# A change to a kernel

A Trainium2 kernel in raw Bass. Each change is traced through the code before it is run; then its result is given, and at the end why.

## The inputs

From the reference program:

~~~python
kernel_name = 'mk_adaln_d1_jaxref_r2_60d3a0'
~~~

The reference program's inputs, by name, type and shape:

~~~text
L0_attn_hidden_states: float32 [1, 8192, 512]
L0_attn_Wq: float32 [512, 512]
L0_attn_bq: float32 [512]
L0_attn_Wk: float32 [512, 512]
L0_attn_bk: float32 [512]
L0_attn_Wv: float32 [512, 512]
L0_attn_bv: float32 [512]
L0_attn_Wo: float32 [512, 512]
L0_attn_bo: float32 [512]
L0_ffn_Wv: float32 [512, 512]
L0_ffn_bv: float32 [512]
L0_ffn_Wg: float32 [8, 512]
L0_ffn_bg: float32 [8]
L0_ffn_Wp: float32 [8, 8, 512]
L0_ffn_alpha: float32 []
L0_ffn_g_r: float32 [8]
L0_ffn_b_r: float32 [8]
L0_ffn_g_c: float32 [8]
L0_ffn_b_c: float32 [8]
L0_ffn_W1: float32 [8, 32, 512]
L0_ffn_b1: float32 [8, 32]
L0_ffn_W2: float32 [8, 512, 32]
L0_ffn_b2: float32 [8, 512]
L0_c: float32 [1, 512]
L0_wmod: float32 [512, 3072]
~~~

## The kernel

This version passes the check below. Parts that the changes do not touch are left out, as marked.

~~~python
from contextlib import ExitStack
import concourse.bass as bass
from concourse import mybir
ALU = mybir.AluOpType
ACT = mybir.ActivationFunctionType
AX = mybir.AxisListType
F32 = mybir.dt.float32
F32R = mybir.dt.float32r
P = 128
D = 512
KB = D // P
HEADS = 16
DH = D // HEADS
# ... lines 14 to 18 left out
C = HID + PV + E
# ... lines 20 to 32 left out
def f32(ap):
    return ap.bitcast(F32)
# ... lines 35 to 55 left out
def build(nc, x, Wq, bq, Wk, bk, Wv, bv, Wo, bo, fWv, fbv, Wg, bg, Wp, alpha, g_r, b_r, g_c, b_c,
# ... lines 57 to 67 left out
    with ctx:
        def sb(name, shape, dt=F32, stack=ctx):
            return stack.enter_context(nc.sbuf_tensor(name, shape, dt))
        def sem(name):
            return ctx.enter_context(nc.semaphore(name))
        ps = ctx.enter_context(nc.psum_tensor("ps", [P, 8, D], F32))
        ident = sb("ident", [P, P])
# ... lines 75 to 77 left out
        half = sb("half", [P, 2 * E])
        raw_v = sb("raw_v", [P, KB, D])
        bo_ga = sb("bo_ga", [P, D])
        bvp_col = sb("bvp_col", [P, KB])
# ... lines 82 to 87 stand in the diff
        wvT = sb("wvT", [P, KB, D])
        woT = raw_v
        sb_col = sb("sb_col", [P, KB])
        cb1_col = sb("cb1_col", [P, KB])
        small = sb("small", [P, 2])
        qf = sb("qf", [P, 2, D])
        out_t = qf
        xin = sb("xin", [P, 2, D])
        stats = sb("stats", [P, 2, 6])
        mv = sb("mv", [P, 2, 2])
        veps = sb("veps", [P, 2])
        rstd = sb("rstd", [P, 2])
        xn = sb("xn", [P, 2, D])
# ... lines 101 to 108 stand in the diff
        v_lo = sb("v_lo", [P, KB, D], F32R)
        c_hi = sb("c_hi", [P, KB, C], F32R)
        c_lo = sb("c_lo", [P, KB, C], F32R)
        w2_hi = sb("w2_hi", [P, 2, D], F32R)
# ... lines 113 to 128 left out
        wtmp = sb("wtmp", [P, 2, D], F32, early)
        catT = sb("catT", [P, KB, CG * DH], F32, early)
        acc_c = sb("acc_c", [P, C], F32, early)
        wq_hi = sb("wq_hi", [P, KB, D], F32R, early)
        wq_lo = sb("wq_lo", [P, KB, D], F32R, early)
        wk_hi = sb("wk_hi", [P, KB, D], F32R, early)
        wk_lo = sb("wk_lo", [P, KB, D], F32R, early)
        bk_row = sb("bk_row", [P, D], F32, early)
        bq_row = sb("bq_row", [P, D], F32, early)
        xn_hi = sb("xn_hi", [P, 2, D], F32R, early)
        xn_lo = sb("xn_lo", [P, 2, D], F32R, early)
        zk = sb("zk", [P, 2, D], F32, early)
        xq = sb("xq", [P, 2, D], F32, early)
# ... lines 142 to 199 left out
        outer = x1[:, 5 * D:6 * D].rearrange("p (b n) -> p b n", n=P)
        late.close()
        c_in = sem("c_in")
# ... lines 203 to 214 stand in the diff
        v_in = sem("v_in")
        o_in = sem("o_in")
        fv_in = sem("fv_in")
# ... lines 218 to 223 left out
        pool_step = sem("pool_step")
        dve_const = sem("dve_const")
        dve_step = sem("dve_step")
# ... lines 227 to 232 stand in the diff
        mt_dve = sem("mt_dve")
        mt_act = sem("mt_act")
        kvm_done = sem("kvm_done")
# ... lines 236 to 239 left out
        prep_hi = sem("prep_hi")
        prep_taken = sem("prep_taken")
# ... lines 242 to 248 left out
        xn_done = sem("xn_done")
        xnh_done = sem("xnh_done")
        xnl_done = sem("xnl_done")
        xTb_done = sem("xTb_done")
        xTh_done = sem("xTh_done")
        xTl_done = sem("xTl_done")
# ... lines 255 to 332 left out
        bank_xT = ps[:, 4, :]
        bank_k, bank_q = ps[:, 6, :], ps[:, 7, :]
        bank_qaT, bank_x2T = ps[:, 4, :], ps[:, 5, :]
        def bank_y(h):
            return ps[:, h, :]
        def bank_o(h):
            return ps[:, 2 + 4 * h, :]
        def bank_f(h):
# ... lines 341 to 346 stand in the diff
        BANK["bq"] = 3
        IN_LOOP = len(JOBS)
        JOBS += ["ks", "kv", "g0", "g1", "g2", "g3"]
        BANK.update(zip(JOBS[IN_LOOP:], (5, 6, 0, 1, 2, 3)))
        JOB = {j: n for n, j in enumerate([j for j in JOBS if j[0] != "o" and j[:2] != "w2"])}
        SUMMED = {j: n for n, j in enumerate([j for step_jobs in PREP.values() for j in step_jobs
# ... lines 353 to 355 left out
        TAKE = {j: n for n, j in enumerate([j for j in JOBS if j not in SUMMED])}
        def bank(j):
            return ps[:, BANK[j], :]
        def bank_free(eng, j):
            before = [k for k in JOBS[:JOBS.index(j)] if BANK[k] == BANK[j]]
            if before and before[-1] in TAKE:
                eng.wait_ge(prep_taken, TAKE[before[-1]] + 1)
# ... lines 363 to 365 left out
                   + [j for j in JOBS if j[:2] in ("fv", "w2") or j[0] == "u"] + ["g0", "g1", "g2", "g3"])
        HI = {j: n for n, j in enumerate(HI_JOBS)}
        TMP_JOBS = [j for j in HI_JOBS if j[0] in "fw"]
# ... lines 369 to 375 stand in the diff
            return slice(DH * i, DH * (i + 1))
        def slab(raw, b):
            return raw.rearrange("p (g j f) -> p g j f", j=KB, f=DH)[:, :, b, :]
        def groups(row):
            return row.rearrange("p (g t) -> p g t", t=DH)
        def quarters(row):
# ... lines 382 to 387 stand in the diff
            sp.dma_start(c_col[:, 0, :], c.rearrange("a (p b) -> p (a b)", p=P)).then_inc(c_in, 16)
            sp.dma_start(xin[:, 0, :], xt[rows(0), :]).then_inc(x_in[0], 16)
            wm = wmod.rearrange("(p b) (v n) -> p b v n", p=P, n=D)
# ... lines 391 to 407 stand in the diff
                    v = MOD2_LOADS[i]
                    sp.wait_ge(prep_psum, JOB["sa"] + 1)
                    if v >= 2:
                        sp.wait_ge(mod2_done, KB * (v - 1))
                    sp.dma_start(wm_in[:, v % 2, :, :], wm[:, :, v + 2, :]).then_inc(wmv_in[v], 16)
                if i == T:
                    sp.wait_ge(xn_done, T)
# ... lines 415 to 420 left out
                if i == 3:
                    sp.wait_ge(rows_cleared, 2)
                    for n, src in enumerate((bv, fbv)):
                        for q in range(KB):
                            sp.dma_start(col_in[DH * q:DH * q + 1, n, :],
                                         src.rearrange("(a n) -> a n", a=1)[:, q * P:(q + 1) * P]).then_inc(rows_in, 16)
                    for row, src in ((bo_ga, bo), (fbv_row, fbv)):
                        row_load(row[:], src, rows_in)
                if i in (4, 5, 7, 8):
                    n = (4, 5, 7, 8).index(i)
                    cols = slice(n * P, (n + 1) * P)
                    sp.dma_start(raw_cat[quarter(n), 0:E, :], W1[:, :, cols].rearrange("e i f -> i e f")).then_inc(cat_in, 16)
                    sp.dma_start(raw_cat[quarter(n), E:E + PV // DH, :],
                                 Wp[:, :, cols].rearrange("(g e) q f -> (e q) g f", g=PV // DH)).then_inc(cat_in, 16)
                    sp.dma_start(raw_cat[DH * n:DH * n + E, CG - 1, :], Wg[:, cols]).then_inc(cat_in, 16)
# ... lines 436 to 438 left out
                if i in (14, 15):
                    sp.dma_start(raw_w2[:, i - 14, :],
                                 W2[4 * (i - 14):4 * (i - 13), :, :].rearrange("e (t g) i -> (e t) (g i)", t=DH)).then_inc(w2_in, 16)
                if i == 16:
                    sp.dma_start(bcat[:, 0:HID], b1.rearrange("(a e) i -> a (e i)", a=1).to_broadcast([P, HID])).then_inc(w2_in, 16)
# ... lines 444 to 446 left out
                    sp.dma_start(al[:, 0:1], alpha.to_broadcast([P, 1])).then_inc(w2_in, 16)
# ... lines 448 to 458 left out
            def bx_load(j):
                sp.dma_start(xin[:], xt[pair_rows(j), :].rearrange("(h p) d -> p h d", p=P)).then_inc(bx_in, 16)
            def q_load(j):
                wait_count(sp, q_back, 64 * j)
                for i in range(KB):
                    sp.dma_start(q_of(j)[DH * i:DH * (i + 1), :].rearrange("p (n f) -> p n f", f=P),
                                 q_dram[pair_rows(j), i * P:(i + 1) * P].rearrange("(n t) f -> t n f", t=DH)).then_inc(q_back, 16)
            def step(i, s):
                if live(i + 2, T) and not (isinstance(i, int) and i < 0):
                    sp.wait_ge(xn_done, i + 3)
                    sp.dma_start(xn_dram[rows(i + 2), :], xn[:, s, :]).then_inc(xn_out[s], 16)
                if live(i + 4, T):
                    wait_count(sp, xn_done, i + 3)
                    sp.dma_start(xin[:, s, :], xt[rows(i + 4), :]).then_inc(x_in[s], 16)
# ... lines 473 to 475 left out
                if live(i + 2, T) and not (isinstance(i, int) and i < 0):
                    sp.wait_ge(xn_out[s], bounced(i + 2, s))
                    sp.wait_ge(xTb_done, i + 1)
                    for c4 in range(KB):
                        sp.dma_start(xq[DH * c4:DH * (c4 + 1), s, :].rearrange("p (g f) -> p g f", f=P),
                                     xn_dram[rows(i + 2), c4 * P:(c4 + 1) * P].rearrange("(g t) f -> t g f", t=DH)).then_inc(xq_in[s], 16)
# ... lines 482 to 502 left out
        def _(pool):
            steps = [0]
            def link(ins):
                steps[0] += 1
                ins.then_inc(pool_step, 1)
                pool.wait_ge(pool_step, steps[0])
            link(nc.gpsimd.memset(ident[:], 0.0))
            nc.gpsimd.affine_select(out=ident[:], in_=ident[:], compare_op=ALU.not_equal, fill=1.0,
                                    base=0, pattern=[[-1, P]], channel_multiplier=1).then_inc(pool_const, 1)
            link(nc.gpsimd.memset(headmask[:], 1.0))
            hm = headmask[:].rearrange("p (g d) -> p g d", d=DH)
            link(nc.gpsimd.affine_select(out=hm, in_=hm, compare_op=ALU.is_ge, fill=0.0, base=0,
                                         pattern=[[-DH, P // DH], [0, DH]], channel_multiplier=1))
            nc.gpsimd.affine_select(out=hm, in_=hm, compare_op=ALU.is_ge, fill=0.0, base=DH - 1,
                                    pattern=[[DH, P // DH], [0, DH]], channel_multiplier=-1).then_inc(pool_const, 1)
            nc.gpsimd.memset(col_in[:], 0.0).then_inc(rows_cleared, 1)
            nc.gpsimd.memset(raw_cat[:, CG - 1, :], 0.0).then_inc(rows_cleared, 1)
# ... lines 520 to 528 stand in the diff
                                            ALU.pow).then_inc(rstd_done, 1)
                if live(i, T):
                    pool.wait_ge(kf_done, i + 1)
                    wait_count(pool, ks_done, i)
                    nc.gpsimd.tensor_tensor(ks_acc[:], ks_acc[:], kf[:, s, :], ALU.add).then_inc(ks_done, 1)
# ... lines 534 to 541 stand in the diff
                wait_count(pool, x1_done, 2 * j)
                nc.gpsimd.tensor_tensor(xb[:], xin[:], bo_ga[:].unsqueeze(1).to_broadcast([P, 2, D]),
                                        ALU.add).then_inc(xb_done, 1)
            pool.wait_ge(weights_ready, 1)
# ... lines 546 to 554 left out
            def q_times_ks(j):
                pool.wait_ge(q_back, 64 * (j + 1))
                wait_count(pool, den_done, j)
                nc.gpsimd.tensor_tensor(qks[:].rearrange("p h (g f) -> p (h g) f", f=P),
                                        q_of(j).rearrange("p (n f) -> p n f", f=P),
                                        ks_q[:].unsqueeze(1).to_broadcast([P, 2 * KB, P]),
# ... lines 561 to 566 left out
            def row_scale(j):
                pool.wait_ge(bveps_done, j + 1)
                wait_count(pool, x2_done, 2 * j)
                nc.gpsimd.tensor_tensor(rstd[:], veps[:], neg_half[:, 0:2], ALU.pow).then_inc(brstd_done, 1)
                pool.wait_ge(brstd_done, j + 1)
                nc.gpsimd.tensor_tensor(shift[:], neg_mean[:], rstd[:], ALU.mult).then_inc(shift_done, 1)
# ... lines 573 to 591 left out
        def _(act):
            act.wait_ge(c_in, 16)
            nc.scalar.activation(c_col[:, 1, :], c_col[:, 0, :], ACT.Exp, scale=-1.0).then_inc(c_exp, 1)
            def hi_scaled(j, dst, col):
                act.wait_ge(prep_psum, JOB[j] + 1)
                nc.scalar.activation(dst, bank(j)[:, 0:dst.shape[1]], ACT.Copy, scale=col).then_inc(prep_hi, 1)
            def hi_tmp(j, dst):
                act.wait_ge(prep_tmp, TMP[j] + 1)
                nc.scalar.copy(dst, wtmp[:, TMP[j] % 2, :]).then_inc(prep_hi, 1)
            def prepare(i, n):
                for j in prep_job(i, n):
                    b = int(j[-1]) if j[-1].isdigit() else 0
                    if j in ("ga", "gb"):
                        act.wait_ge(prep_psum, JOB[j] + 1)
                        nc.scalar.copy(wtmp[:, 1, :], bank(j)).then_inc(prep_taken, 1)
# ... lines 607 to 612 left out
                    elif j == "bc":
                        act.wait_ge(w2_in, 16 * SMALL_LOADS)
                        nc.scalar.activation(al[:, 1:2], al[:, 0:1], ACT.Exp, scale=-1.0).then_inc(al_exp, 1)
            def xT_high(i, s):
                act.wait_ge(xTb_done, i + 2)
                wait_count(act, xTl_done, i)
                wait_count(act, q_psum, i)
                nc.scalar.copy(xT_hi[:, 1 - s, :], bank_xT).then_inc(xTh_done, 1)
            def xn_high(i, s):
# ... lines 622 to 637 stand in the diff
                if live(i - 1, T):
                    act.wait_ge(zq_done, i)
                    wait_count(act, qf_done, i - 2)
                    nc.scalar.activation(exp_q[:, 1 - s, :], zq[:, 1 - s, :], ACT.Relu, scale=-1.0).then_inc(rq_done, 1)
                    act.wait_ge(rq_done, i)
                    nc.scalar.activation(exp_q[:, 1 - s, :], exp_q[:, 1 - s, :], ACT.Exp, scale=-1.0).then_inc(eq_done, 1)
                prepare(i, 0)
                if live(i, T):
                    act.wait_ge(zk_done, i + 1)
                    wait_count(act, kf_done, i - 1)
                    nc.scalar.activation(exp_k[:, s, :], zk[:, s, :], ACT.Relu, scale=-1.0).then_inc(rk_done, 1)
                    act.wait_ge(rk_done, i + 1)
                    nc.scalar.activation(exp_k[:, s, :], exp_k[:, s, :], ACT.Exp, scale=-1.0).then_inc(ek_done, 1)
# ... lines 651 to 655 left out
                    nc.scalar.copy(k_hi[:, s, :], kf[:, s, :]).then_inc(kh_done, 1)
# ... lines 657 to 663 left out
            for b in (2, 3):
                nc.scalar.activation(mt[b].rearrange("p (j i d) -> p i j d", i=KB, j=KB),
                                     ps[:, b, :].rearrange("p (i j d) -> p i j d", i=KB, j=KB), ACT.Copy,
                                     scale=ca4_col[:, b:b + 1]).then_inc(mt_act, 1)
            for b in range(KB):
                act.wait_ge(prep_psum, JOB[f"g{b}"] + 1)
                nc.scalar.copy(g_hi[:, b, :], bank(f"g{b}")).then_inc(prep_hi, 1)
            def x2T_high(j, h):
# ... lines 672 to 674 left out
                nc.scalar.copy(xT_hi[:, h, :], bank_x2T).then_inc(x2Th_done, 1)
            def qT_high(j, h):
# ... lines 677 to 680 left out
                nc.scalar.copy(qT_hi[:, h, :], qTf[:, h, :]).then_inc(qTh_done, 1)
            def den_plus_eps(j):
                act.wait_ge(den_done, j + 1)
                wait_count(act, zr_done, j)
                nc.scalar.activation(den_eps[:], den[:], ACT.Copy, bias=1e-6).then_inc(deneps_done, 1)
            def aT_high(j, h):
# ... lines 687 to 692 left out
                nc.scalar.copy(aT_hi[:, h, :], bank_qaT[:, 0:2 * P]).then_inc(aTh_done, 1)
            def functions(j):
                act.wait_ge(zf_done, 2 * j + 2)
                wait_count(act, c2_done, j)
                nc.scalar.activation(sq[:], zf[:, :, HID:HID + PV], ACT.Square, scale=PD ** -0.5).then_inc(sq_done, 1)
                wait_count(act, hz_done, j)
                nc.scalar.activation(th[:], zf[:, :, 0:HID], ACT.Tanh, scale=0.5).then_inc(th_done, 1)
# ... lines 700 to 703 left out
            def deviations(j, h):
# ... lines 705 to 707 left out
                nc.scalar.activation(neg_mean[:, h:h + 1], row_sum[:, h:h + 1], ACT.Copy,
                                     scale=-1.0 / D).then_inc(neg_mean_done, 1)
# ... lines 710 to 713 left out
            def variances_eps(j):
                act.wait_ge(sq_sum_done, 2 * j + 2)
                wait_count(act, brstd_done, j)
                nc.scalar.activation(veps[:], sq_sum[:], ACT.Copy, bias=EPS, scale=1.0 / D).then_inc(bveps_done, 1)
            def normalised(j, h):
                act.wait_ge(shift_done, j + 1)
                nc.scalar.activation(xn[:, h, :], x1_of(j, h), ACT.Identity, bias=shift[:, h:h + 1],
                                     scale=rstd[:, h:h + 1]).then_inc(x2_done, 1)
# ... lines 722 to 750 left out
        def _(dve):
            steps = [0]
            def link(ins):
                steps[0] += 1
                ins.then_inc(dve_step, 1)
                dve.wait_ge(dve_step, steps[0])
# ... lines 757 to 760 left out
            def statistics(i, s):
                dve.wait_ge(x_in[s], landed(i, s))
                nc.vector.bn_stats(stats[:, s, :], xin[:, s, :]).then_inc(stats_done, 1)
                dve.wait_ge(stats_done, i + 1)
            def mean_var(i, s):
                nc.vector.bn_aggr(mv[:, s, :], stats[:, s, :]).then_inc(mv_done, 1)
            def var_eps(i, s):
                dve.wait_ge(mv_done, i + 1)
                nc.vector.tensor_scalar(veps[:, s:s + 1], mv[:, s, 1:2], EPS, None, ALU.add).then_inc(veps_done, 1)
            def normed(i, s):
                dve.wait_ge(rstd_done, i + 1)
                if isinstance(i, int) and i <= 3:
                    wait_count(dve, xTb_done, i - 1)
                else:
# ... lines 775 to 781 stand in the diff
                dve.wait_ge(xTl_done, i)
                nc.vector.transpose(bank_xT.rearrange("p (j g t) -> p g j t", j=KB, g=KB),
                                    xq[:, s, :].rearrange("p (g j f) -> p g j f", g=KB, j=KB)).then_inc(xTb_done, 1)
            def xT_low(i, s):
                dve.wait_ge(xTh_done, i + 1)
                wait_count(dve, q_psum, i - 1)
                nc.vector.tensor_tensor(xT_lo[:, s, :], bank_xT, f32(xT_hi[:, s, :]), ALU.subtract).then_inc(xTl_done, 1)
# ... lines 789 to 792 left out
            link(nc.vector.tensor_scalar(c_col[:, 2, :], c_col[:, 1, :], 1.0, None, ALU.add))
            link(nc.vector.reciprocal(c_col[:, 1, :], c_col[:, 2, :]))
            nc.vector.tensor_tensor(c_col[:, 2, :], c_col[:, 0, :], c_col[:, 1, :], ALU.mult).then_inc(silu_done, 1)
            def full(j):
                dve.wait_ge(prep_psum, JOB[j] + 1)
            def taken_by(ins, j):
                ins.then_inc(prep_taken, 1)
                dve.wait_ge(prep_taken, TAKE[j] + 1)
            accs = [0]
            def accumulate(acc, src, col, first):
                if accs[0]:
                    dve.wait_ge(acc_step, accs[0])
                if first:
                    ins = nc.vector.tensor_scalar(acc, src, col, None, ALU.mult)
                else:
                    ins = nc.vector.scalar_tensor_tensor(out=acc, in0=src, scalar=col, in1=acc, op0=ALU.mult, op1=ALU.add)
                ins.then_inc(acc_step, 1)
                accs[0] += 1
            normed(0, 0)
            def low(j, src, col, hi, lo):
# ... lines 813 to 843 stand in the diff
                dve.wait_ge(wmv_in[v], 16)
                if b == 0:
                    ins = nc.vector.tensor_scalar(mod2[:, v, :], wm_in[:, v % 2, b, :], c_col[:, 2, b:b + 1], None, ALU.mult)
                else:
                    dve.wait_ge(mod2_done, KB * v + b)
                    ins = nc.vector.scalar_tensor_tensor(out=mod2[:, v, :], in0=wm_in[:, v % 2, b, :],
                                                         scalar=c_col[:, 2, b:b + 1], in1=mod2[:, v, :],
                                                         op0=ALU.mult, op1=ALU.add)
                ins.then_inc(mod2_done, 1)
            def gate(j, v):
                dve.wait_ge(prep_taken, TAKE[j] + 1)
                g, sign = wtmp[:, 1, :], wtmp[:, 0, :]
                link(nc.vector.tensor_scalar(sign, g, 0.0, 2.0, ALU.is_ge, ALU.mult))
                link(nc.vector.tensor_scalar(sign, sign, 1.0, None, ALU.subtract))
                link(nc.vector.tensor_tensor(g, g, sign, ALU.mult))
                link(nc.vector.scalar_tensor_tensor(out=mod2[:, v, :], in0=g, scalar=0.25,
                                                    in1=sign, op0=ALU.max, op1=ALU.mult))
            def scaled(i):
                for j in prep_job(i, 1):
                    if j in TMP:
# ... lines 864 to 866 left out
                        else:
                            bank_free(dve, j)
                            dve.wait_ge(w2_in, 16 * SMALL_LOADS)
                            nc.vector.transpose(bank(j).rearrange("p (t g) -> p g t", t=DH),
                                                groups(raw_w2[:, int(j[-1]), :])).then_inc(w_turned, 1)
# ... lines 872 to 874 left out
            def tmp_low(j, lo, hi):
                dve.wait_ge(prep_tmp, TMP[j] + 1)
                dve.wait_ge(prep_hi, HI[j] + 1)
                return nc.vector.tensor_tensor(lo, wtmp[:, TMP[j] % 2, :], f32(hi), ALU.subtract)
            LOGITS = slice(HID + PV, C)
            def prepare(i, n):
                for j in prep_job(i, n):
# ... lines 882 to 890 left out
                    if j[:3] == "cat":
                        dve.wait_ge(cat_in, 16 * 3 * KB)
                        nc.vector.transpose(groups(catT[:, b, :]),
                                            raw_cat[:].rearrange("p g (j f) -> p g j f", f=DH)[:, :, b, :]).then_inc(w_turned, 1)
# ... lines 895 to 897 left out
                        nc.vector.tensor_scalar(catT[:, b, LOGITS], catT[:, b, LOGITS], small[:, 1:2], None,
                                                ALU.subtract).then_inc(cat_done, 1)
# ... lines 900 to 907 left out
                    if j[0] == "o":
                        bank_free(dve, j)
                        dve.wait_ge(o_in, 16 * KB)
                        nc.vector.transpose(groups(bank(j)), slab(raw_o[:], b)).then_inc(w_turned, 1)
# ... lines 912 to 922 left out
                    elif j == "sb":
                        nc.vector.tensor_copy(sb_col[:], bank(j)[:, 0:KB])
                        taken_by(nc.vector.tensor_scalar(cb1_col[:], bank(j)[:, KB:2 * KB], 1.0, None, ALU.add), j)
                    elif j[:2] == "fv":
                        tmp_low(j, v_lo[:, b, :], v_hi[:, b, :])
                        accumulate(acc_fv[:], bank(j), sb_col[:, b:b + 1], b == 0)
                    elif j[0] == "u":
                        low(j, bank(j)[:, 0:C], cb1_col[:, b:b + 1], c_hi[:, b, :], c_lo[:, b, :])
                        accumulate(acc_c[:], bank(j)[:, 0:C], sb_col[:, b:b + 1], False)
                    elif j == "bc":
                        dve.wait_ge(w2_in, 16 * SMALL_LOADS)
                        link(nc.vector.memset(bcat[:, HID:HID + PV], 0.0))
                        link(nc.vector.tensor_reduce(small[:, 0:1], bcat[:, LOGITS], AX.X, ALU.add))
                        link(nc.vector.tensor_scalar(small[:, 1:2], small[:, 0:1], 1.0 / E, None, ALU.mult))
                        link(nc.vector.tensor_scalar(bcat[:, LOGITS], bcat[:, LOGITS], small[:, 1:2], None, ALU.subtract))
                        taken_by(nc.vector.tensor_tensor(bf_row[:], bank(j)[:, 0:C], bcat[:], ALU.add), j)
                    elif j == "bfv":
                        taken_by(nc.vector.tensor_tensor(b2raw[:], bank(j), b2raw[:], ALU.add), j)
                        link(nc.vector.tensor_tensor(b2raw[:], b2raw[:], gb, ALU.mult))
                        for h in range(2):
                            hi, lo = slice(64 * h, 64 * h + 2 * E), slice(64 * h + 32, 64 * h + 32 + E)
# ... lines 944 to 949 stand in the diff
            def b2_and_value_bias():
                dve.wait_ge(w2_in, 16 * SMALL_LOADS)
                dve.wait_ge(mod2_done, 4 * KB)
                nc.vector.memset(f32(b2st[:]), 0.0)
                link(nc.vector.tensor_tensor(b2raw[:], b2raw[:], fbv_row[:], ALU.add))
            def router_constants():
                dve.wait_ge(al_exp, 1)
                link(nc.vector.tensor_scalar(al[:, 2:3], al[:, 1:2], 1.0, None, ALU.add))
                link(nc.vector.reciprocal(al[:, 3:4], al[:, 2:3]))
                link(nc.vector.tensor_scalar(rt[:, 2, :], rt[:, 2, :], al[:, 3:4], None, ALU.mult))
                link(nc.vector.scalar_tensor_tensor(out=rt[:, 4, :], in0=rt[:, 3, :], scalar=al[:, 3:4], in1=rt[:, 0, :],
                                                    op0=ALU.mult, op1=ALU.add))
                nc.vector.tensor_copy(small[:, 0:1], bf_row[:, 0:1]).then_inc(weights_ready, 1)
            def step(i, s):
                if live(i - 1, T):
                    dve.wait_ge(q_psum, i)
                    wait_count(dve, q_out[1 - s], landed(i - 1, 1 - s) - 16)
                    nc.vector.tensor_tensor(zq[:, 1 - s, :], bank_q, bq_row[:], ALU.add).then_inc(zq_done, 1)
# ... lines 968 to 973 left out
                if live(i - 1, T):
                    dve.wait_ge(eq_done, i)
                    nc.vector.scalar_tensor_tensor(out=qf[:, 1 - s, :], in0=zq[:, 1 - s, :], scalar=0.0,
                                                   in1=exp_q[:, 1 - s, :], op0=ALU.max, op1=ALU.add).then_inc(qf_done, 1)
                if live(i, T):
# ... lines 979 to 981 left out
                    nc.vector.tensor_tensor(zk[:, s, :], bank_k, bk_row[:], ALU.add).then_inc(zk_done, 1)
                if early_turn:
                    for b in range(KB):
                        low_q(b)
                    xT_low(i + 1, 1 - s)
                prepare(i, 0)
                if ahead:
                    normed(i + 2, s)
                if live(i + 1, T) and not early_turn:
                    turned_x(i + 1, 1 - s)
                if live(i, T):
                    dve.wait_ge(ek_done, i + 1)
                    nc.vector.scalar_tensor_tensor(out=kf[:, s, :], in0=zk[:, s, :], scalar=0.0,
                                                   in1=exp_k[:, s, :], op0=ALU.max, op1=ALU.add).then_inc(kf_done, 1)
                    scaled(i)
                    if live(i + 1, T) and not early_turn:
                        xT_low(i + 1, 1 - s)
                    dve.wait_ge(kf_done, i + 1)
                    dve.wait_ge(kh_done, i + 1)
                    wait_count(dve, m_done, i - 1)
                    nc.vector.tensor_tensor(k_lo[:, s, :], kf[:, s, :], f32(k_hi[:, s, :]), ALU.subtract).then_inc(kl_done, 1)
# ... lines 1003 to 1008 stand in the diff
                    b2_and_value_bias()
                if isinstance(i, int) and i == PREP_STEPS - 1:
                    router_constants()
# ... lines 1012 to 1015 left out
            for b in (0, 1):
                nc.vector.tensor_scalar(mt[b].rearrange("p (j i d) -> p i j d", i=KB, j=KB),
                                        ps[:, b, :].rearrange("p (i j d) -> p i j d", i=KB, j=KB),
                                        ca4_col[:, b:b + 1], None, ALU.mult).then_inc(mt_dve, 1)
            full("ks")
            nc.vector.tensor_copy(ks_row[:], bank("ks")).then_inc(ks_row_done, 1)
            for i in range(KB):
                quad = slice(DH * i, DH * (i + 1))
                nc.vector.tensor_copy(ks_q[quad, :], bank("ks")[quad, i * P:(i + 1) * P]).then_inc(ksq_done, 1)
            dve.wait_ge(ks_row_done, 1)
            heads = headmask[:].rearrange("p (i d) -> p i d", d=DH)
            for b in range(KB):
                last = nc.vector.scalar_tensor_tensor(out=outer[:, b, :].rearrange("p (i d) -> p i d", d=DH),
# ... lines 1029 to 1034 left out
            def denominators(j):
                dve.wait_ge(qks_done, j + 1)
                wait_count(dve, deneps_done, j)
                nc.vector.tensor_reduce(den[:].rearrange("p h n -> p (h n)"), qks[:].rearrange("p h (n d) -> p (h n) d", d=DH),
                                        AX.X, ALU.add).then_inc(den_done, 1)
# ... lines 1040 to 1044 left out
            for b in (0, 2):
# ... lines 1046 to 1049 left out
                ins = nc.vector.tensor_tensor(kvm[:, pair, :], kvm[:, pair, :], outer[:, pair, :], ALU.add)
                ins.then_inc(kvm_done, 1)
            dve.wait_ge(kvm_done, 2)
            nc.vector.tensor_copy(small[:, 0:1], kvm[:, 0, 0:1]).then_inc(prep_taken, 1)
            denominators(0)
            dve.wait_ge(b_cleared, 3)
            for b in range(KB):
                j = f"g{b}"
                dve.wait_ge(prep_hi, HI[j] + 1)
                nc.vector.tensor_tensor(g_lo[:, b, :], bank(j), f32(g_hi[:, b, :]), ALU.subtract).then_inc(prep_taken, 1)
# ... lines 1060 to 1075 left out
            def x2T_low(j, h):
                t = 2 * j + h
                dve.wait_ge(x2Th_done, t + 1)
                nc.vector.tensor_tensor(xT_lo[:, h, :], bank_x2T, f32(xT_hi[:, h, :]), ALU.subtract).then_inc(x2Tl_done, 1)
            def qT_low(j, h):
                t = 2 * j + h
                dve.wait_ge(qTh_done, t + 1)
                nc.vector.tensor_tensor(qT_lo[:, h, :], qTf[:, h, :], f32(qT_hi[:, h, :]), ALU.subtract).then_inc(qTl_done, 1)
# ... lines 1084 to 1088 left out
            def aT_low(j, h):
                t = 2 * j + h
                dve.wait_ge(aTh_done, t + 1)
                nc.vector.tensor_tensor(aT_lo[:, h, :], bank_qaT[:, 0:2 * P], f32(aT_hi[:, h, :]),
                                        ALU.subtract).then_inc(aTl_done, 1)
            def biased(j, h):
# ... lines 1095 to 1097 left out
                nc.vector.tensor_tensor(zf[:, h, 0:C], bank_f(h), bf_row[:], ALU.add).then_inc(zf_done, 1)
            def probes(j):
                dve.wait_ge(sq_done, j + 1)
                wait_count(dve, cn_done, j)
                nc.vector.tensor_reduce(c2[:].rearrange("p h e -> p (h e)"), sq[:].rearrange("p h (e q) -> p (h e) q", q=PD),
                                        AX.X, ALU.add).then_inc(c2_done, 1)
            def finished(j, h):
# ... lines 1105 to 1109 left out
                nc.vector.tensor_tensor(out_t[:, h, :], bank_y(h),
                                        x1_of(j, h), ALU.add).then_inc(fin_done, 1)
# ... lines 1112 to 1130 left out
            def scores(j):
# ... lines 1132 to 1138 left out
                nc.vector.tensor_tensor(sx[:, :, 0:E], s3[:], bias_row.unsqueeze(1).to_broadcast([P, 2, E]),
                                        ALU.add).then_inc(sx_done, 1)
# ... lines 1141 to 1145 left out
                nc.vector.tensor_tensor(sm[:], sx[:, :, 0:E], over(m8[:, :, 0], [P, 2, E]), ALU.subtract).then_inc(sm_done, 1)
# ... lines 1147 to 1149 left out
            def weights(j):
# ... lines 1151 to 1155 left out
                nc.vector.tensor_reduce(wsum[:], wn[:], AX.X, ALU.add).then_inc(wsum_done, 1)
# ... lines 1157 to 1164 left out
                nc.vector.tensor_copy(ws_pair[:, :, :, 0:E].bitcast(F32R),
                                      wt[:].unsqueeze(2).to_broadcast([P, 2, 2, E])).then_inc(wth_done, 1)
# ... lines 1167 to 1171 left out
                nc.vector.tensor_tensor(ws_pair[:, :, 0, E:2 * E], wt[:], ws_pair[:, :, 0, 0:E],
                                        ALU.subtract).then_inc(aw_done, 1)
# ... lines 1174 to 1214 left out
        def _(pe):
            pe.wait_ge(dve_const, 1)
            pe.wait_ge(pool_const, 1)
            def three(dst, parts, start, stop, low_ready=None, n_low=0):
# ... lines 1219 to 1223 left out
                for n, (ah, al_, bh, bl) in enumerate(parts):
                    last = nc.tensor.matmul(dst, al_, bh, start=False, stop=stop and n == len(parts) - 1)
                return last
            def transposes(j, raw, fb):
                bank_free(pe, j)
                for n in range(KB):
                    last = nc.tensor.transpose(natural(bank(j))[:, :, n, :], raw[:, n, fb * P:(fb + 1) * P], ident[:])
                last.then_inc(prep_psum, 1)
            def sum_rows(j, acc):
                bank_free(pe, j)
                nc.tensor.matmul(bank(j)[:, 0:acc.shape[1]], ones[:], acc, start=True, stop=True).then_inc(prep_psum, 1)
            def warm_up(bank, n):
                for _ in range(n):
                    nc.tensor.matmul(ps[:, bank, 0:P], ones[:], ones[:], start=True, stop=True)
            warm_up(5, WARM_UP)
            def columns(j, col, parts):
                for b in range(KB):
                    for n, (part, pick) in enumerate(parts):
                        last = nc.tensor.matmul(bank(j)[:, col + b:col + b + 1], part[:, b * P:(b + 1) * P], pick,
                                                start=(n == 0), stop=(n == len(parts) - 1))
# ... lines 1244 to 1269 stand in the diff
            SUMS = {"ga": 0, "gb": 3}
            def prepare(i, n):
                for j in prep_job(i, n):
# ... lines 1273 to 1275 left out
                    if j == "bq":
                        pe.wait_ge(q_turned, KB)
                        bias_rows(j, q_turn)
# ... lines 1279 to 1293 left out
                    elif j[0] == "u":
                        pe.wait_ge(cat_done, KB)
                        bank_free(pe, j)
                        for d in range(KB):
                            last = nc.tensor.matmul(bank(j)[:, 0:C], raw_fv[:, d, b * P:(b + 1) * P], catT[:, d, 0:C],
                                                    start=(d == 0), stop=(d == KB - 1))
                        last.then_inc(prep_psum, 1)
# ... lines 1301 to 1306 left out
            def step(i, s):
                if live(i, T):
                    if isinstance(i, int) and i == 0:
                        pe.wait_ge(wlo_done, KB)
                    pe.wait_ge(xTh_done, i + 1)
                    wait_count(pe, zk_done, i)
                    three(bank_k, [(xT_hi[:, s, b * P:(b + 1) * P], xT_lo[:, s, b * P:(b + 1) * P],
# ... lines 1314 to 1319 stand in the diff
                    p = 1 - s
                    first = isinstance(i, int) and i == 1
# ... lines 1322 to 1327 stand in the diff
                        blk = slice(b * P, (b + 1) * P)
                        last = three(ps[:, b, :], [(xn_hi[:, p, blk], xn_lo[:, p, blk], k_hi[:, p, :], k_lo[:, p, :])],
                                     first, final)
                    last.then_inc(m_done, 1)
                prepare(i, 1)
                if live(i, T):
                    if isinstance(i, int) and i == 0:
                        pe.wait_ge(wlo_done, 2 * KB)
                    wait_count(pe, zq_done, i)
                    three(bank_q, [(xT_hi[:, s, b * P:(b + 1) * P], xT_lo[:, s, b * P:(b + 1) * P],
                                    wq_hi[:, b, :], wq_lo[:, b, :]) for b in range(KB)], True, True).then_inc(q_psum, 1)
# ... lines 1339 to 1342 left out
            for b in range(KB):
                blk = slice(b * P, (b + 1) * P)
                for f, ready, n in ((0, mt_dve, 1), (2, mt_act, 1), (1, mt_dve, 2), (3, mt_act, 2)):
                    pe.wait_ge(ready, n)
                    last = nc.tensor.matmul(bank("kv")[:, blk], wvT[:, f, blk], mt[f][:, blk], start=(f == 0), stop=(f == KB - 1))
            last.then_inc(prep_psum, 1)
            for b in range(KB):
                pe.wait_ge(kvm_done, b // 2 + 1)
                nc.tensor.matmul(bank(f"g{b}"), kvm[:, b, :], woT[:, b, :], start=True, stop=True).then_inc(prep_psum, 1)
# ... lines 1352 to 1378 left out
            def turn(dst, src, n):
                for b in range(n):
                    blk = slice(b * P, (b + 1) * P)
                    last = nc.tensor.transpose(dst[:, blk], src[:, blk], ident[:])
                return last
            def turn_hidden(j, h):
# ... lines 1385 to 1389 left out
                turn(bank_qaT, aw[:, h, :], 2).then_inc(aT_psum, 1)
            def turn_x2(j, h):
# ... lines 1392 to 1394 left out
                turn(bank_x2T, xn[:, h, :], KB).then_inc(x2T_psum, 1)
            def step_b(j):
                if isinstance(j, int) and j == 0:
                    pe.wait_ge(prep_taken, len(TAKE))
# ... lines 1399 to 1454 left out
~~~

## The check

Each version is built for the chip and then run in the instruction-level simulator with its race detector on. The run must end, and the outputs must be finite and agree with the reference within bounds. A version can fail by a data race, a semaphore race, a deadlock, NaN or inf, wrong values, a read of memory that it has not written, or a refusal by the build. The simulator fills memory that was never written with NaN and refuses most reads of bytes that still belong to an earlier tile.

## Change 1, to the kernel above

~~~diff
--- before.py
+++ after.py
@@ -82,6 +82,8 @@
         rt = sb("rt", [P, 5, E])
         al = sb("al", [P, 4])
         mod_turn = sb("mod_turn", [P, 2, P])
+        mod_turn4 = sb("mod_turn4", [P, 2, P])
+        ca1_col = sb("ca1_col", [P, KB])
         ca4_col = sb("ca4_col", [P, KB])
         ks_acc = sb("ks_acc", [P, D])
         c_col = sb("c_col", [P, 3, KB])
@@ -101,8 +103,8 @@
         xT_hi = sb("xT_hi", [P, 2, D], F32R)
         xT_lo = sb("xT_lo", [P, 2, D], F32R)
         first = ExitStack()
-        raw_k = sb("raw_k", [P, KB * D], F32, first)
-        raw_q = sb("raw_q", [P, KB * D], F32, first)
+        raw_k = sb("raw_k", [P, KB, D], F32, first)
+        raw_q = sb("raw_q", [P, KB, D], F32, first)
         wm_in = sb("wm_in", [P, 2, KB, D], F32, first)
         first.close()
         v_hi = sb("v_hi", [P, KB, D], F32R)
@@ -203,12 +205,15 @@
         wk_in = sem("wk_in")
         wq_in = sem("wq_in")
         silu_done = sem("silu_done")
+        k_psum_turned = sem("k_psum_turned")
+        q_psum_turned = sem("q_psum_turned")
         k_turned = sem("k_turned")
         q_turned = sem("q_turned")
         o_turned = sem("o_turned")
         bias_turned = sem("bias_turned")
         w_turned = sem("w_turned")
-        xp_done = sem("xp_done")
+        ca_done = sem("ca_done")
+        rows_kept = sem("rows_kept")
         wma_in = [sem(f"wma_in{b}") for b in range(KB)]
         wmv_in = [sem(f"wmv_in{v}") for v in range(4)]
         bias_in = sem("bias_in")
@@ -227,6 +232,7 @@
         c_exp = sem("c_exp")
         al_exp = sem("al_exp")
         mod2_done = sem("mod2_done")
+        mod4_turned = sem("mod4_turned")
         acc_step = sem("acc_step")
         wlo_done = sem("wlo_done")
         cat_done = sem("cat_done")
@@ -341,6 +347,7 @@
             return ps[:, 3 + 4 * h, 0:C]
         JOBS = ["sa", "bk"]
         BANK = {"sa": 0, "bk": 2}
+        K_BANK, Q_BANK = (5, 6, 7, 2), (3, 5, 7, 4)
         for step_jobs in PREP.values():
             JOBS += [j for j in step_jobs if j and j[0] != "v" and j[:3] != "cat"]
             BANK.update({j: 5 for j in step_jobs if j})
@@ -369,7 +376,8 @@
         TMP = {j: n for n, j in enumerate(TMP_JOBS)}
         k_turn = [exp_k[:, 0, :], exp_k[:, 1, :], zk[:, 0, :], zk[:, 1, :]]
         q_turn = [exp_q[:, 0, :], exp_q[:, 1, :], zq[:, 0, :], zq[:, 1, :]]
-        sa4_col = mod_turn[:, 0, :].rearrange("p (j t) -> p j t", t=DH)[:, :, 0]
+        sa1_col = mod_turn[:, 0, :].rearrange("p (j t) -> p j t", t=DH)[:, :, 0]
+        sa4_col = mod_turn4[:, 0, :].rearrange("p (j t) -> p j t", t=DH)[:, :, 0]
         fbv_col = col_turn[:, 1, :].rearrange("p (j t) -> p j t", t=DH)[:, :, 0]
         bv_col = col_turn[:, 0, :].rearrange("p (j t) -> p j t", t=DH)[:, :, 0]
         def quarter(i):
@@ -382,6 +390,10 @@
             return row.rearrange("p (j i d) -> p i j d", i=KB, j=KB)
         def natural(row):
             return row.rearrange("p (i j d) -> p i j d", i=KB, j=KB)
+        def moved(row, t):
+            return quarters(row) if t < 2 else row
+        def kept(row, t):
+            return natural(row) if t < 2 else row
         block = ctx.enter_context(nc.Block())
         @block.sync
         def _(sp):
@@ -391,17 +403,14 @@
             def quarter_load(raw, src, i, signal):
                 sp.dma_start(raw[quarter(i), :].rearrange("p (g f) -> p g f", f=P),
                              src[:, i * P:(i + 1) * P].rearrange("(g t) f -> t g f", t=DH)).then_inc(signal, 16)
-            def turned_load(raw, src, signal):
-                for i in range(KB):
-                    quarter_load(raw, src, i, signal)
             def row_load(row, src, signal):
                 sp.dma_start(row, src.rearrange("(a n) -> a n", a=1).to_broadcast([P, row.shape[1]])).then_inc(signal, 16)
-            turned_load(raw_k, Wk, wk_in)
+            sp.dma_start(raw_k[:], Wk.rearrange("(r p) f -> p r f", p=P)).then_inc(wk_in, 16)
             for b in range(KB):
                 sp.dma_start(wm_in[:, :, b, :], wm[:, b, 0:2, :]).then_inc(wma_in[b], 16)
+            sp.dma_start(raw_q[:], Wq.rearrange("(r p) f -> p r f", p=P)).then_inc(wq_in, 16)
             sp.dma_start(xin[:, 1, :], xt[rows(1), :]).then_inc(x_in[1], 16)
             row_load(bk_row[:], bk, bias_in)
-            turned_load(raw_q, Wq, wq_in)
             row_load(bq_row[:], bq, bias_in)
             def loads(i):
                 if i in MOD2_LOADS:
@@ -520,9 +529,6 @@
             link(nc.gpsimd.memset(ks_acc[:], 0.0))
             pool.wait_ge(dve_const, 1)
             def step(i, s):
-                if -1 <= i <= 0:
-                    pool.wait_ge(xn_done, i + 2)
-                    nc.gpsimd.tensor_copy(quarters(xq[:, 1 - s, :]), natural(xn[:, 1 - s, :])).then_inc(xp_done, 1)
                 if live(i + 2, T):
                     wait_count(pool, veps_done, i + 3)
                     nc.gpsimd.tensor_tensor(rstd[:, s:s + 1], veps[:, s:s + 1], neg_half[:, 0:1],
@@ -534,8 +540,8 @@
                 if live(i + 1, T):
                     pool.wait_ge(xnh_done, i + 2)
                     pool.wait_ge(xn_done, i + 2)
-                    nc.gpsimd.tensor_tensor(quarters(xn_lo[:, 1 - s, :]), natural(xn[:, 1 - s, :]),
-                                            quarters(f32(xn_hi[:, 1 - s, :])), ALU.subtract).then_inc(xnl_done, 1)
+                    nc.gpsimd.tensor_tensor(moved(xn_lo[:, 1 - s, :], i + 1), kept(xn[:, 1 - s, :], i + 1),
+                                            moved(f32(xn_hi[:, 1 - s, :]), i + 1), ALU.subtract).then_inc(xnl_done, 1)
             sweep_tiles(step, -2, T - 1)
             def biased_x(j):
                 pool.wait_ge(bx_in, 16 * (j + 1))
@@ -622,16 +628,26 @@
                 act.wait_ge(xn_done, i + 1)
                 wait_count(act, m_done, i - 1)
                 wait_count(act, xnl_done, i - 1)
-                nc.scalar.copy(quarters(xn_hi[:, s, :]), natural(xn[:, s, :])).then_inc(xnh_done, 1)
+                nc.scalar.copy(moved(xn_hi[:, s, :], i), kept(xn[:, s, :], i)).then_inc(xnh_done, 1)
+            def evacuate(banks, turn, b, raw_turned, done):
+                act.wait_ge(raw_turned, b + 1)
+                nc.scalar.copy(turn[b], ps[:, banks[b], :]).then_inc(done, 1)
             xT_high(-1, 1)
+            for b in range(KB):
+                evacuate(K_BANK, k_turn, b, k_psum_turned, k_turned)
             xn_high(0, 0)
-            act.wait_ge(prep_taken, TAKE["sa"] + 1)
+            act.wait_ge(ca_done, 1)
             for b in range(KB):
                 act.wait_ge(k_turned, b + 1)
-                nc.scalar.activation(wk_hi[:, b, :], k_turn[b], ACT.Copy, scale=ca4_col[:, b:b + 1]).then_inc(prep_hi, 1)
+                nc.scalar.activation(wk_hi[:, b, :], k_turn[b], ACT.Copy, scale=ca1_col[:, b:b + 1]).then_inc(prep_hi, 1)
+            for b in range(KB):
+                evacuate(Q_BANK, q_turn, b, q_psum_turned, q_turned)
             for b in range(KB):
                 act.wait_ge(q_turned, b + 1)
-                nc.scalar.activation(wq_hi[:, b, :], q_turn[b], ACT.Copy, scale=ca4_col[:, b:b + 1]).then_inc(prep_hi, 1)
+                nc.scalar.activation(wq_hi[:, b, :], q_turn[b], ACT.Copy, scale=ca1_col[:, b:b + 1]).then_inc(prep_hi, 1)
+            act.wait_ge(prep_taken, TAKE["sa"] + 1)
+            for n in range(2):
+                nc.scalar.copy(wtmp[:, n, :], ps[:, n, :]).then_inc(rows_kept, 1)
             def step(i, s):
                 if i == 0:
                     xT_high(i, s)
@@ -775,7 +791,8 @@
                     dve.wait_ge(xn_out[s], bounced(i - 2, s))
                 wait_count(dve, xnh_done, i - 1)
                 wait_count(dve, xnl_done, i - 1)
-                nc.vector.tensor_scalar(xn[:, s, :], xin[:, s, :], mv[:, s, 0:1], rstd[:, s:s + 1],
+                dst, src = (xn[:, s, :], xin[:, s, :]) if i < 2 else (quarters(xn[:, s, :]), natural(xin[:, s, :]))
+                nc.vector.tensor_scalar(dst, src, mv[:, s, 0:1], rstd[:, s:s + 1],
                                         ALU.subtract, ALU.mult).then_inc(xn_done, 1)
             def turned_x(i, s):
                 dve.wait_ge(xq_in[s], regrouped(i, s))
@@ -813,31 +830,30 @@
                 dve.wait_ge(prep_hi, HI[j] + 1)
                 return nc.vector.scalar_tensor_tensor(out=lo, in0=src, scalar=col, in1=f32(hi),
                                                       op0=ALU.mult, op1=ALU.subtract)
-            dve.wait_ge(wk_in, 16 * KB)
+            xT_low(0, 0)
+            full("sa")
+            for n in (1, 0):
+                for i in range(KB):
+                    last = nc.vector.transpose(groups(mod_turn[quarter(i), n, :]),
+                                               natural(ps[quarter(i), n, :])[:, :, i, :])
+                    last.then_inc(bias_turned, 1)
+                if n == 1:
+                    dve.wait_ge(bias_turned, KB)
+                    nc.vector.tensor_scalar(ca1_col[:], groups(mod_turn[:, 1, :])[:, :, 0], 1.0, None,
+                                            ALU.add).then_inc(ca_done, 1)
+            dve.wait_ge(bias_turned, 2 * KB)
+            taken_by(nc.vector.tensor_copy(small[:, 0:1], mod_turn[:, 0, 0:1]), "sa")
             for b in range(KB):
-                nc.vector.transpose(groups(k_turn[b]), slab(raw_k[:], b)).then_inc(k_turned, 1)
-            xT_low(0, 0)
+                low(f"k{b}", k_turn[b], ca1_col[:, b:b + 1], wk_hi[:, b, :], wk_lo[:, b, :]).then_inc(wlo_done, 1)
             statistics(1, 1)
             mean_var(1, 1)
             var_eps(1, 1)
-            full("sa")
-            for n in (1, 0):
-                for i in range(KB):
-                    nc.vector.transpose(mod_turn[quarter(i), n, :],
-                                        ps[quarter(i), n, i * P:(i + 1) * P]).then_inc(bias_turned, 1)
-            dve.wait_ge(bias_turned, 2 * KB)
-            taken_by(nc.vector.tensor_scalar(ca4_col[:], groups(mod_turn[:, 1, :])[:, :, 0], 1.0, None, ALU.add), "sa")
-            for b in range(KB):
-                low(f"k{b}", k_turn[b], ca4_col[:, b:b + 1], wk_hi[:, b, :], wk_lo[:, b, :]).then_inc(wlo_done, 1)
-            normed(1, 1)
             dve.wait_ge(bias_in, 32)
             full("bk")
             taken_by(nc.vector.tensor_tensor(bk_row[:], bank("bk"), bk_row[:], ALU.add), "bk")
-            dve.wait_ge(wq_in, 16 * KB)
-            for b in range(KB):
-                nc.vector.transpose(groups(q_turn[b]), slab(raw_q[:], b)).then_inc(q_turned, 1)
+            normed(1, 1)
             def low_q(b):
-                low(f"q{b}", q_turn[b], ca4_col[:, b:b + 1], wq_hi[:, b, :], wq_lo[:, b, :]).then_inc(wlo_done, 1)
+                low(f"q{b}", q_turn[b], ca1_col[:, b:b + 1], wq_hi[:, b, :], wq_lo[:, b, :]).then_inc(wlo_done, 1)
             GA, SB, CB, GB = range(4)
             ga, gb = mod2[:, GA, :], mod2[:, GB, :]
             def modulation(v, b):
@@ -944,6 +960,14 @@
                             nc.vector.tensor_copy(b2st[hi, h, :], b2raw[hi, :])
                             link(nc.vector.tensor_copy(b2st[lo, h, :], b2raw[lo, :]))
                             link(nc.vector.tensor_tensor(b2st[lo, h, :], b2raw[lo, :], f32(b2st[lo, h, :]), ALU.subtract))
+            def mod_columns(n):
+                dve.wait_ge(rows_kept, 2)
+                for i in range(KB):
+                    nc.vector.transpose(mod_turn4[quarter(i), n, :],
+                                        wtmp[quarter(i), n, i * P:(i + 1) * P]).then_inc(mod4_turned, 1)
+                dve.wait_ge(mod4_turned, KB * (2 - n))
+                if n == 1:
+                    link(nc.vector.tensor_scalar(ca4_col[:], groups(mod_turn4[:, 1, :])[:, :, 0], 1.0, None, ALU.add))
             def bias_columns():
                 dve.wait_ge(rows_in, 160)
                 link(nc.vector.transpose(col_turn[:].rearrange("p n f -> p (n f)"), col_in[:].rearrange("p n f -> p (n f)")))
@@ -1003,6 +1027,8 @@
                 if 1 <= i <= 4 * KB:
                     modulation((i - 1) // KB, (i - 1) % KB)
                 prepare(i, 1)
+                if i in (2, 4):
+                    mod_columns(1 if i == 2 else 0)
                 if i == 15:
                     bias_columns()
                 if i == 24:
@@ -1244,26 +1270,37 @@
                 return last
             all_rows = ones[:, 0:1]
             def turn_x(t, s):
-                pe.wait_ge(xp_done, t + 1)
+                pe.wait_ge(xn_done, t + 1)
                 wait_count(pe, xTl_done, t)
                 for b in range(KB):
-                    last = nc.tensor.transpose(bank_xT[:, b * P:(b + 1) * P], xq[:, s, b * P:(b + 1) * P], ident[:])
+                    last = nc.tensor.transpose(bank_xT[:, b * P:(b + 1) * P], xn[:, s, b * P:(b + 1) * P], ident[:])
                 last.then_inc(xTb_done, 1)
+            def turn_weight(raw, b, bank_of, done):
+                for n in range(KB):
+                    last = nc.tensor.transpose(ps[:, bank_of[b], n * P:(n + 1) * P], raw[:, n, b * P:(b + 1) * P], ident[:])
+                last.then_inc(done, 1)
             def bias_rows(j, turn):
                 bank_free(pe, j)
                 for b in range(KB):
-                    last = nc.tensor.matmul(bank(j), sa4_col[:, b:b + 1].to_broadcast([P, P]), turn[b],
+                    last = nc.tensor.matmul(bank(j), sa1_col[:, b:b + 1].to_broadcast([P, P]), turn[b],
                                             start=(b == 0), stop=(b == KB - 1))
                 last.then_inc(prep_psum, 1)
+            turn_x(0, 0)
+            pe.wait_ge(wk_in, 16)
+            for b in range(KB):
+                turn_weight(raw_k, b, K_BANK, k_psum_turned)
             pe.wait_ge(silu_done, 1)
             for b in range(KB):
                 pe.wait_ge(wma_in[b], 16)
                 for v in range(2):
                     last = nc.tensor.matmul(ps[:, v, :], c_col[:, 2, b:b + 1].to_broadcast([P, P]), wm_in[:, v, b, :],
                                             start=(b == 0), stop=(b == KB - 1))
-                if b == 0:
-                    turn_x(0, 0)
             last.then_inc(prep_psum, 1)
+            pe.wait_ge(wq_in, 16)
+            pe.wait_ge(k_turned, KB - 1)
+            pe.wait_ge(xTl_done, 1)
+            for b in range(KB):
+                turn_weight(raw_q, b, Q_BANK, q_psum_turned)
             pe.wait_ge(prep_taken, TAKE["sa"] + 1)
             pe.wait_ge(k_turned, KB)
             bias_rows("bk", k_turn)
@@ -1314,6 +1351,7 @@
                                     wk_hi[:, b, :], wk_lo[:, b, :]) for b in range(KB)], True, True,
                           xTl_done, i + 1).then_inc(k_psum, 1)
                 if i == 0:
+                    pe.wait_ge(q_turned, KB)
                     turn_x(1, 1)
                 prepare(i, 0)
                 if live(i - 1, T):
@@ -1322,6 +1360,7 @@
                     final = isinstance(i, int) and i == T
                     if first:
                         pe.wait_ge(prep_taken, TAKE["bq"] + 1)
+                        pe.wait_ge(rows_kept, 2)
                     pe.wait_ge(xnl_done, i)
                     pe.wait_ge(kl_done, i)
                     for b in range(KB):
~~~

### Trace

1. The hunks, in order.
 - New tiles `mod_turn4` (1 KiB per partition) and `ca1_col`. `raw_k`/`raw_q` keep 8 KiB but become `[P, KB, D]`.
 - Semaphores `k_psum_turned`, `q_psum_turned`, `ca_done`, `rows_kept`, `mod4_turned` are added; `xp_done` goes.
 - `K_BANK` = (5,6,7,2), `Q_BANK` = (3,5,7,4). `sa1_col` reads `mod_turn`, and `sa4_col` now reads `mod_turn4`. Helpers `moved`/`kept` are added.
 - SP: one DMA each for Wk and Wq, with Wq issued earlier.
 - Pool: the `xq` copy is removed; `xn_lo` uses `moved`/`kept`.
 - ACT: evacuates K and Q from PSUM, scales by `ca1_col`, and copies banks 0 and 1 to `wtmp`.
 - DVE: `normed` permutes from tile 2, the `sa` turn is reordered, the weight transposes are removed, and `mod_columns` is added.
 - PE: weight transposes are added, `turn_x` reads `xn`, and there are new waits on `q_turned` and `rows_kept`.

2. Is the weight layout still right? The load puts `Wk[r*128+p, f]` at `raw_k[p, r, f]`. `turn_weight` then gives bank b, partition f, column n*128+p = `Wk[n*128+p, b*128+f]`: block b is input features b*128..b*128+127 and the output order is natural. Before, block b held features i*128+b*32+f at partition 32i+f. The input features are now natural, so `xT` and the scales must match.

3. `xT` for tiles 0 and 1: PE turns `xn[:, s, b*P:(b+1)*P]`, which is natural and matches. For tile 2 onward, `normed` stores feature i*128+j*32+d at column j*128+i*32+d. SP puts `xn_dram` column c4*128+f on partitions 32*c4+t. `turned_x` sends block j', f to partition 32*c4+f, block j'. With c4=j and j'=i, feature i*128+j*32+d lands in block i at partition 32j+d. That is natural too, so all tiles agree.

4. `xn_hi`: for t<2 the source is natural and the destination is `quarters`. For t≥2 both are plain, and `xn` is already in `quarters` order. `xn_lo` follows with `i + 1`. So M keeps its permuted rows, which `ca4_col` scales at the end.

5. Scales. Every partition of ps bank n holds the same row. `natural(ps[quarter(i), n, :])[:, :, i, :]` selects columns g*128+i*32+d, so `mod_turn[32i+d, n, g*32+t]` = mod[g*128+32i+d]. Column g at t=0 is natural block g, so `ca1_col` and `sa1_col` fit step 2. `mod_turn4` repeats the old formula, so `ca4_col` keeps the permuted order. `wtmp[:, n, :]` is a copy of bank n, its right source.

6. `bias_turned` rises by one per transpose: 4 after n=1, 8 after n=0. The wait at `KB` precedes the read that forms `ca1_col`. The `low` calls read `ca1_col` on DVE after `prep_hi`, which ACT raises only past `act.wait_ge(ca_done, 1)`, so the same-engine read after write is covered too.

7. PE start: `turn_x(0, 0)` waits `xn_done` 1. K goes to banks 5, 6, 7, 2. Bank 5 was warmed up by PE itself, and the Trainium skill's tensor-engine page says matmuls start and complete in program order. Then `sa` fills banks 0 and 1. ACT reads a K bank only after `k_psum_turned` b+1.

8. Can Q overwrite an unread bank? Bank 3 is unused. Bank 5 was K b=0 and bank 7 was K b=2; `pe.wait_ge(k_turned, KB - 1)` means three evacuations, b=0..2. Bank 4 held xT for tile 0; `pe.wait_ge(xTl_done, 1)` covers DVE, and `xT_low` itself waited `xTh_done` 1, covering ACT. Bank 2 (K b=3) goes to `bk` after `k_turned` KB.

9. After Q: bank 6 for `bank_k` is free because `k_turned` KB was waited. Bank 4 for `turn_x(1, 1)`, bank 7 for `bank_q`, bank 3 for `bq` and bank 5 for preparation jobs all follow `pe.wait_ge(q_turned, KB)` in step 0. A DVE writer into bank 5 in a later step comes after `low_q`, which needed `prep_hi` of Q.

10. Banks 0 and 1: DVE reads them, then `taken_by(..., "sa")` signals after `bias_turned` 8. ACT copies only after that. PE's first M matmul waits `rows_kept` 2. The PSUM collision warning (readers against readers too) is met.

11. Do the queues form a cycle? ACT runs `xT_high(-1,1)`, K evacuation, `xn_high`, `ca_done`, wk_hi, Q evacuation, wq_hi, `rows_kept`. DVE runs `xT_low(0,0)` (needs `xTh_done` 1), `sa`, low k (needs wk_hi), statistics of tile 1, `bk`, `normed(1,1)`. PE reaches Q on `k_turned` 3 and `xTl_done` 1, both already produced. Pool's rstd for tile 1 needs `veps_done` 2, which DVE gives before `normed(1,1)`. The `bk` sum needs `prep_taken` of `sa` and K, both earlier. In step 0, PE k needs `wlo_done` 4, and its turn of tile 1 needs wq evacuated and `xn_done` 2. ACT `xT_high(0,0)` then feeds DVE's `xT_low(1,1)`. No cycle appears.

12. Is `xn` overwritten while PE reads it? `normed(2,0)` waits `xTb_done` 1 and `normed(3,1)` waits `xTb_done` 2, so PE has finished those transposes. `xq` for tile 2 has no earlier user left.

13. Region reuse: `v_hi` and later tiles lie over `raw_k`, `raw_q` and `wm_in`. PE is now the reader of the raw weights. ACT waited `k_psum_turned` and `q_psum_turned` up to 4, and DVE follows through `prep_hi`, so later writes by either are ordered. `wk_in`/`wq_in` have single 16 increments and waits for 16.

14. Does `wtmp` survive until steps 2 and 4? `mod_columns` runs on DVE at i=2 for row 1 and i=4 for row 0. Gate `ga` needs `mod2` v=0, finished by `modulation(0, 3)` at i=4. The ACT copy into `wtmp[:, 1, :]` presumably follows that sum, and row 1 has been turned by then with `mod4_turned` 4 waited. A gate in step 4 slot 1 would write `wtmp[:, 0, :]` before `mod_columns(0)`, since `prepare(i, 1)` comes first. The PREP table and the scaled jobs' slots are left out, so this stays open.

15. Other openings: the reads of `sa4_col` are unprinted, though the column jobs with `bv_col` cannot precede step 15, well past step 4. `i < 2` on a rolled-loop index rests on the omitted sweep; the printed `1 <= i <= 4 * KB` compares the same index without a guard. The space total cannot be formed; growth is about 1 KiB.

16. Weighing: the layout algebra agrees on every path and each reused bank has a closing wait. The riskiest new access is PE's Q transpose into bank 4 and the former K banks, closed by `pe.wait_ge(k_turned, KB - 1)` and `pe.wait_ge(xTl_done, 1)`. The residue is `wtmp` in the unseen schedule, which would give wrong values if clobbered. The forecast is that the version should pass.

Verdict before the run: it passes the check (chance of passing: 77 in 100).

### Result

The version passed the check. It also gave the right result on a Trainium2 chip.

## Why change 1 passed

A near version failed with a data race:

~~~text
PsumBankConflict: PSUM bank conflict (core 0): Activation READ(ps) and the earlier DVE READ(ps) both use PSUM bank 0, partitions 0-31, and nothing orders them: the earlier instruction is DVE instruction #18 and engine Activation is only synchronized with DVE instructions through #17.
Prior Instruction I-5481 : DVE StreamTranspose out=[dt.float32@mod_turn_set:[[256, 32], [1, 128]]] in=[dt.float32@ps_set:[[4096, 32], [128, 4], [1, 32]]]  update:S[bias_turned]++1
Current Instruction I-2377 : ACT TensorCopy out=[dt.float32@wtmp_set:[[1024, 128], [1, 512]]] in=[dt.float32@ps_set:[[4096, 128], [1, 512]]]  update:S[rows_kept]++1
~~~

From that version to this one:

~~~diff
--- before.py
+++ after.py
@@ -646,4 +646,5 @@
                 act.wait_ge(q_turned, b + 1)
                 nc.scalar.activation(wq_hi[:, b, :], q_turn[b], ACT.Copy, scale=ca1_col[:, b:b + 1]).then_inc(prep_hi, 1)
+            act.wait_ge(prep_taken, TAKE["sa"] + 1)
             for n in range(2):
                 nc.scalar.copy(wtmp[:, n, :], ps[:, n, :]).then_inc(rows_kept, 1)
@@ -1027,6 +1028,6 @@
                     modulation((i - 1) // KB, (i - 1) % KB)
                 prepare(i, 1)
-                if i in (6, 9):
-                    mod_columns(1 if i == 6 else 0)
+                if i in (2, 4):
+                    mod_columns(1 if i == 2 else 0)
                 if i == 15:
                     bias_columns()
~~~

The change moves ACT's `prep_taken` wait. It used to stand before `wk_hi`; that place now has `act.wait_ge(ca_done, 1)`. `ca_done` is raised inside the `for n in (1, 0)` loop, after the bank 1 transposes only, so it says nothing about DVE's reads of bank 0. ACT then copies banks 0 and 1 into `wtmp`.

What keeps this right is `act.wait_ge(prep_taken, TAKE["sa"] + 1)` before that copy. `"sa"` is the first job, so the wait is for a count of 1. `taken_by(..., "sa")` raises it only after `dve.wait_ge(bias_turned, 2 * KB)`, that is, after all eight transposes.

The near version lacks that line. It also runs `mod_columns` in steps 6 and 9 in place of 2 and 4, but those transposes read `wtmp` and are neither access in the message. Its message names the pair: the DVE `StreamTranspose` I-5481, DVE #18, raising `bias_turned`, and the ACT copy I-2377, raising `rows_kept`. Both read bank 0 on partitions 0-31, so I-5481 is the n=0, i=0 transpose. ACT was ordered only through #17, likely the `ca1_col` instruction that raises `ca_done`.

The rule is on the Trainium skill's PSUM page: two engines on one bank and quadrant at once collide, reads against reads included, with error 1004 and wrong data. The near version on a chip was not run.

The trace in hindsight. The forecast was right. Step 10 decided it: the order from eight transposes through `prep_taken` to the `wtmp` copy, with readers counted as colliding. Step 16 ranked the Q banks as the riskiest access, while the near version broke on bank 0. 

Step 14 rested on the left-out PREP table and on an ACT copy it called "presumably" later. The pass settles that doubt for the simulated schedule. Step 15 rested on unprinted `sa4_col` reads, the omitted sweep and a space total that could not be formed; the build and the right values settle those. Step 9's order after `low_q` rests on `early_turn`, whose definition is left out.

To carry over. When an early signal replaces a wait that covered several PSUM banks, check that each later reader on another engine still waits for the last access to its own bank, reads against reads included.
